# A change to a kernel

A Trainium2 kernel in Tile for eight cores. Each change is traced through the code before it is run; then its result is given, and at the end why.

## The inputs

From the reference program:

~~~python
kernel_name = 'mk_xattn_ffn_d1_seqx_r8_b61e9e'
~~~

The reference program's inputs, by name, type and shape, before any split over the cores:

~~~text
x: bfloat16 [64, 128, 128]
ctx_1024: bfloat16 [64, 120, 128]
L0_xattn_wq: bfloat16 [128, 128]
L0_xattn_bq: bfloat16 [128]
L0_xattn_wk: bfloat16 [128, 128]
L0_xattn_bk: bfloat16 [128]
L0_xattn_wv: bfloat16 [128, 128]
L0_xattn_bv: bfloat16 [128]
L0_xattn_wo: bfloat16 [128, 128]
L0_xattn_bo: bfloat16 [128]
L0_ffn_gate_w: bfloat16 [8, 128]
L0_ffn_expert_bias: bfloat16 [8]
L0_ffn_w1: bfloat16 [8, 128, 352]
L0_ffn_w2: bfloat16 [8, 352, 128]
L0_ffn_w3: bfloat16 [8, 128, 352]
~~~

## The kernel

This version passes the check below. Lines that stand in the diff are not repeated here, as marked.

~~~python
import concourse.bass as bass
import concourse.tile as tile
from concourse import mybir
from concourse.masks import make_identity
F32 = mybir.dt.float32
BF16 = mybir.dt.bfloat16
I32 = mybir.dt.int32
U32 = mybir.dt.uint32
ALU = mybir.AluOpType
ACTF = mybir.ActivationFunctionType
AX = mybir.AxisListType
_AXES = ("core_a", "core_b", "hbm")
def input_shard_spec():
    return {"x": (_AXES, None, None), "ctx_1024": (_AXES, None, None)}
def kernel(tc, ins, outs):
    nc = tc.nc
    S, K, D, H, E, HID = 128, 120, 128, 16, 8, 352
    G = 4
    HP = 384
    W = 258
    out = outs[0]
    with (
        tc.sbuf_pool(name="const", bufs=1) as const,
        tc.sbuf_pool(name="work", bufs=4) as work,
        tc.sbuf_pool(name="probs", bufs=4) as probs,
        tc.psum_pool(name="ps_s", bufs=2) as ps_s,
        tc.psum_pool(name="ps", bufs=3) as ps,
        tc.psum_pool(name="ps_o", bufs=1) as ps_o,
        tc.sbuf_pool(name="moe", bufs=8) as moe,
    ):
        xv = ins["x"].rearrange("(g b) s d -> g (b s) d", g=G).rearrange("g (p i) d -> p g i d", i=2)
        cv = ins["ctx_1024"].rearrange("(g b) s d -> g (b s) d", g=G).rearrange("g (p i) d -> p g i d", i=2)
        xt = const.tile([S, G, 2, D], BF16, name="xt")
        ct = const.tile([K, G, 2, D], BF16, name="ct")
        wraw = const.tile([D, 4, D], BF16, name="wraw")
        brows = const.tile([1, 4, D], BF16, name="brows")
        gw = const.tile([E, D], BF16, name="gw")
        ebias = const.tile([128, E], F32, name="ebias")
        eb8 = const.tile([E, E], BF16, name="eb8")
        ebc = const.tile([E, 1], BF16, name="ebc")
        w1 = const.tile([D, E, HP], BF16, name="w1")
        w3 = const.tile([D, E, HP], BF16, name="w3")
        w2 = const.tile([128, E, 3, D], BF16, name="w2")
        nc.sync.dma_start(out=xt[:, 0], in_=xv[:, 0])
        nc.scalar.dma_start(out=ct[:, 0], in_=cv[:, 0])
        nc.sync.dma_start(out=wraw[:, 0, :], in_=ins["L0_xattn_wq"][:, :])
        nc.scalar.dma_start(out=wraw[:, 1, :], in_=ins["L0_xattn_wk"][:, :])
        nc.sync.dma_start(out=brows[:, 0, :], in_=ins["L0_xattn_bq"][:].unsqueeze(0))
        nc.scalar.dma_start(out=brows[:, 1, :], in_=ins["L0_xattn_bk"][:].unsqueeze(0))
        nc.sync.dma_start(out=eb8[:], in_=ins["L0_ffn_expert_bias"][:].partition_broadcast(E))
        nc.sync.dma_start(out=ebc[:], in_=ins["L0_ffn_expert_bias"][:].unsqueeze(1))
        nc.sync.dma_start(out=wraw[:, 2, :], in_=ins["L0_xattn_wv"][:, :])
        nc.sync.dma_start(out=xt[:, 1:4], in_=xv[:, 1:4])
        nc.sync.dma_start(out=ct[:, 1:4], in_=cv[:, 1:4])
        nc.sync.dma_start(out=wraw[:, 3, :], in_=ins["L0_xattn_wo"][:, :])
# ... lines 56 to 107 stand in the diff
                one = bass.ds(e, 1)
                nc.sync.dma_start(out=w1[:, p : p + 1, 0:HID], in_=ins["L0_ffn_w1"][one].rearrange("e d h -> d e h"))
                nc.sync.dma_start(out=w3[:, p : p + 1, 0:HID], in_=ins["L0_ffn_w3"][one].rearrange("e d h -> d e h"))
                w2e = ins["L0_ffn_w2"][one]
                nc.sync.dma_start(
# ... lines 113 to 282 stand in the diff
            top = work.tile([S, C, 8], F32, name="top")
            idx = work.tile([S, C, 8], U32, name="idx")
            for c in range(C):
                nc.vector.max(top[:, c, :], sb[:, c, :])
            for c in range(C):
                nc.vector.max_index(idx[:, c, :], top[:, c, :], sb[:, c, :])
# ... lines 289 to 314 stand in the diff
        def shaped(ap, e, c):
            v = ap[:, 0:W] if e < 4 else ap[:, W - 1 :: -1]
            return v.shape_from_register(shp[(c % 4) * 8 + e])
        T = [dict() for _ in range(8)]
        def onehot(c):
            g, i = c // 2, c % 2
            O = T[c]["O"] = moe.tile([S, 2, 256], BF16, name="O")
            x2s = T[c]["x2s"] = moe.tile([S, 2, D], BF16, name="x2s")
            nc.gpsimd.tensor_tensor(
                x2s[:],
                x2[g][:, i, :].unsqueeze(1).to_broadcast([S, 2, D]),
                sel_s[c // 4][:, c % 4, :].unsqueeze(2).to_broadcast([S, 2, D]),
                ALU.mult,
            )
            for j in range(2):
                nc.vector.tensor_scalar(O[:, j, :], io256[:], pos[c // 4][:, c % 4, j : j + 1], None, ALU.is_equal)
        def gather(c):
            O, x2s = T[c]["O"], T[c]["x2s"]
            xp = ps.tile([D, 256], F32, name="xp", tag="p")
            for j in range(2):
                nc.tensor.matmul(xp[:], x2s[:, j, :], O[:, j, :], start=(j == 0), stop=(j == 1))
            nc.scalar.copy(xs_b[c][:, 1 : W - 1], xp[:])
        def scatter_matrix(c):
            O = T[c]["O"]
            sp = ps.tile([128, 2, S], F32, name="scp", tag="p")
            for k in range(2):
                for j in range(2):
                    nc.tensor.matmul(sp[:, k, :], O[:, j, 128 * k : 128 * k + 128], ident[:], start=(j == 0), stop=(j == 1))
            Sm = T[c]["Sm"] = moe.tile([128, 2, S], BF16, name="Sm")
            nc.vector.tensor_copy(Sm[:], sp[:])
        def widths(c):
            nc.tensor.load(pe_regs, wid[c // 4][0:1, c % 4, :])
            for q in range(2):
                step = 1 if q == 0 else -1
                nc.tensor.move_shape(
                    [shp[(c % 4) * 8 + 4 * q + k] for k in range(4)], [[(step, pe_regs[4 * q + k])] for k in range(4)]
                )
        def up(c, t):
            hp = T[c][t] = ps_s.tile([128, 2, 512], F32, name="hp", tag="sp")
            for k, w in enumerate((w1, w3)):
                for e in ORDER:
                    nc.tensor.matmul(
                        shaped(hp[:, k], e, c), w[:, e, 128 * t : 128 * t + 128], shaped(xs_b[c], e, c),
                        start=True, stop=True, skip_group_check=True,
                    )
        def silu(c, t):
            a = T[c]["a", t] = moe.tile([128, 256], BF16, name="a")
            return nc.scalar.activation(a[:], T[c][t][:, 0, 1 : W - 1], ACTF.Silu)
        def mul(c, t):
            nc.vector.tensor_tensor(hT_b[c][:, t, 1 : W - 1], T[c]["a", t][:], T[c][t][:, 1, 1 : W - 1], ALU.mult)
        def down(c):
            yp = T[c]["yp"] = ps_o.tile([D, 512], F32, name="yp", tag="op")
            for e in ORDER:
                for t in range(3):
                    nc.tensor.matmul(
                        shaped(yp, e, c), w2[:, e, t, :], shaped(hT_b[c][:, t], e, c),
                        start=(t == 0), stop=(t == 2), skip_group_check=True,
                    )
        def y_rows(c):
            yT = T[c]["yT"] = moe.tile([D, 256], BF16, name="yT")
            nc.scalar.copy(yT[:], T[c]["yp"][:, 1 : W - 1])
        def y_transpose(c):
            ytp = ps.tile([128, 2, D], BF16, name="ytp", tag="p")
            for k in range(2):
                nc.tensor.transpose(ytp[:, k, :], T[c]["yT"][:, 128 * k : 128 * k + 128], ident[:])
            y = T[c]["y"] = moe.tile([128, 2, D], BF16, name="y")
            nc.vector.tensor_copy(y[:], ytp[:])
        def combine(c):
            g, i = c // 2, c % 2
            rp = ps.tile([S, D], F32, name="rp", tag="p")
# ... lines 385 to 467 stand in the diff
~~~

## The check

Each version is built for the chip and then run in the instruction-level simulator with its race detector on. The run must end, and the outputs must be finite and agree with the reference within bounds. A version can fail by a data race, a semaphore race, a deadlock, NaN or inf, wrong values, a read of memory that it has not written, or a refusal by the build. The simulator fills memory that was never written with NaN and refuses most reads of bytes that still belong to an earlier tile. Tile gives a tile its slot at its first write; tiles of one tag take their slots in the order in which the code first writes them, while other ready work may be reordered; a deadlock over slots is found when the kernel is built.

## Change 1, to the kernel above

~~~diff
--- before.py
+++ after.py
@@ -56,52 +56,101 @@
         nc.sync.dma_start(out=brows[:, 2, :], in_=ins["L0_xattn_bv"][:].unsqueeze(0))
         nc.sync.dma_start(out=brows[:, 3, :], in_=ins["L0_xattn_bo"][:].unsqueeze(0))
         nc.sync.dma_start(out=gw[:], in_=ins["L0_ffn_gate_w"][:, :])
-        nc.scalar.preload_act_table(ACTF.Exp)
         nhalf = const.tile([128, 8], F32, name="nhalf")
-        nc.vector.memset(nhalf[:], -0.5)
         ones1 = const.tile([1, 128], BF16, name="ones1")
-        nc.vector.memset(ones1[:], 1.0)
         ones = const.tile([128, 128], BF16, name="ones")
-        nc.vector.memset(ones[:], 1.0)
         ident = const.tile([128, 128], BF16, name="ident")
-        make_identity(nc, ident[:])
         mask4 = const.tile([128, 4], F32, name="mask4")
-        nc.vector.tensor_reduce(
-            mask4[:], ident[:].rearrange("p (g j d) -> p j g d", g=4, j=4), axis=AX.XY, op=ALU.add
-        )
         va = [const.tile([K, 2, H, 9], BF16, name=f"va{g}") for g in range(G)]
-        for g in range(G):
-            nc.vector.memset(va[g][:, :, :, 8:9], 1.0)
         permT = const.tile([E, E], BF16, name="permT")
         order_i = const.tile([1, E], I32, name="order_i")
         ebb = const.tile([E, 128], BF16, name="ebb")
-        def expert_order():
-            lt = const.tile([E, E], F32, name="lt")
+        lt = const.tile([E, E], F32, name="lt")
+        ecol = const.tile([E, 1], F32, name="ecol")
+        ecb = const.tile([E, 1], BF16, name="ecb")
+        place = const.tile([E, E], F32, name="place")
+        own = const.tile([E, 1], F32, name="own")
+        gt = const.tile([E, E], F32, name="gt")
+        eq = const.tile([E, E], F32, name="eq")
+        rank = const.tile([E, 1], F32, name="rank")
+        wT = [const.tile([D, D], BF16, name=f"wT{i}") for i in range(4)]
+        bias_f = const.tile([D, 2], F32, name="bias_f")
+        gT = const.tile([D, E], BF16, name="gT")
+        xtb = const.tile([S, 2 * G, D], F32, name="xtb")
+        bb = const.tile([S, D], F32, name="bb")
+        brow = const.tile([1, D], BF16, name="brow")
+        bvb = const.tile([D, 1], BF16, name="bvb")
+        xh = [const.tile([S, 2, D], BF16, name=f"xh{g}") for g in range(G)]
+        qm = [const.tile([D, 4, 2, S], BF16, name=f"qm{g}") for g in range(G)]
+        kT = [const.tile([D, 2, K], BF16, name=f"kT{g}") for g in range(G)]
+        x1 = [const.tile([S, 2, D], F32, name=f"x1_{g}") for g in range(G)]
+        x2 = [const.tile([S, 2, D], BF16, name=f"x2_{g}") for g in range(G)]
+        x2T = [const.tile([D, 2, S], BF16, name=f"x2T_{g}") for g in range(G)]
+        tri = const.tile([128, 128], BF16, name="tri")
+        io8 = const.tile([128, E], F32, name="io8")
+        io256 = const.tile([128, 256], BF16, name="io256")
+        xs_b = [const.tile([D, W], BF16, name=f"xs{c}") for c in range(8)]
+        hT_b = [const.tile([128, 3, W], BF16, name=f"hT{c}") for c in range(8)]
+        pos = [const.tile([S, 4, 2], F32, name=f"pos{h}") for h in range(2)]
+        sel_s = [const.tile([S, 4, 2], F32, name=f"sel{h}") for h in range(2)]
+        wid = [const.tile([1, 4, 8], I32, name=f"wid{h}") for h in range(2)]
+        res = [const.tile([S, 2, D], BF16, name=f"res{g}") for g in range(G)]
+        every = [const.tile([S, 8, 2 * D], BF16, name=f"every{g}") for g in range(G)]
+        ov = out.rearrange("(r g b) s d -> r g (b s) d", r=8, g=G).rearrange("r g (p i) d -> p g r (i d)", i=2)
+        sc = 1.0 / (8.0 ** 0.5)
+        steps = []
+        def at(t, fn, *args):
+            steps.append((t, len(steps), fn, args))
+        def dve(t, name, *args, **kw):
+            at(t, lambda: getattr(nc.vector, name)(*args, **kw))
+        def pool(t, name, *args, **kw):
+            at(t, lambda: getattr(nc.gpsimd, name)(*args, **kw))
+        nc.scalar.preload_act_table(ACTF.Exp)
+        dve(8.6, "memset", nhalf[:], -0.5)
+        dve(8.6, "memset", ones1[:], 1.0)
+        dve(8.6, "memset", ones[:], 1.0)
+        for g in range(G):
+            dve(8.7, "memset", va[g][:, :, :, 8:9], 1.0)
+        at(8.6, lambda: make_identity(nc, ident[:]))
+        dve(11.6, "tensor_reduce", mask4[:], ident[:].rearrange("p (g j d) -> p j g d", g=4, j=4), axis=AX.XY, op=ALU.add)
+        def late_constants():
+            kw = dict(channel_multiplier=0, allow_small_or_imprecise_dtypes=True)
             nc.gpsimd.memset(lt[:], 1.0)
             nc.gpsimd.affine_select(
                 out=lt[:], in_=lt[:], compare_op=ALU.is_gt, fill=0.0, base=0, pattern=[[-1, E]], channel_multiplier=1
             )
-            ecol = const.tile([E, 1], F32, name="ecol")
             nc.gpsimd.iota(ecol[:], pattern=[[0, 1]], base=0, channel_multiplier=1, allow_small_or_imprecise_dtypes=True)
-            ecb = const.tile([E, 1], BF16, name="ecb")
+            nc.gpsimd.iota(place[:, 0:4], pattern=[[-2, 4]], base=6, **kw)
+            nc.gpsimd.iota(place[:, 4:8], pattern=[[2, 4]], base=1, **kw)
+        def later_constants():
+            kw = dict(channel_multiplier=0, allow_small_or_imprecise_dtypes=True)
+            nc.gpsimd.memset(tri[:], 1.0)
+            nc.gpsimd.affine_select(
+                out=tri[:], in_=tri[:], compare_op=ALU.is_gt, fill=0.0, base=0, pattern=[[1, 128]], channel_multiplier=-1
+            )
+            nc.gpsimd.iota(io8[:], pattern=[[1, E]], base=0, **kw)
+            nc.gpsimd.iota(io256[:], pattern=[[1, 256]], base=0, **kw)
+            nc.gpsimd.memset(w1[:, :, HID:HP], 0.0)
+            nc.gpsimd.memset(w3[:, :, HID:HP], 0.0)
+            nc.gpsimd.memset(w2[96:128, :, 2, :], 0.0)
+            for c in range(8):
+                nc.gpsimd.memset(xs_b[c][:, 0 : W : W - 1], 0.0)
+                nc.gpsimd.memset(hT_b[c][:, :, 0 : W : W - 1], 0.0)
+        at(12.9, late_constants)
+        at(23.0, later_constants)
+        def expert_order():
             nc.vector.tensor_copy(ecb[:], ecol[:])
-            place = const.tile([E, E], F32, name="place")
-            nc.gpsimd.iota(place[:, 0:4], pattern=[[-2, 4]], base=6, channel_multiplier=0, allow_small_or_imprecise_dtypes=True)
-            nc.gpsimd.iota(place[:, 4:8], pattern=[[2, 4]], base=1, channel_multiplier=0, allow_small_or_imprecise_dtypes=True)
-            own = const.tile([E, 1], F32, name="own")
             nc.vector.tensor_copy(own[:], ebc[:])
-            gt = const.tile([E, E], F32, name="gt")
             nc.vector.tensor_scalar(gt[:], eb8[:], own[:], None, ALU.is_gt)
-            eq = const.tile([E, E], F32, name="eq")
             nc.vector.scalar_tensor_tensor(eq[:], eb8[:], own[:], lt[:], ALU.is_equal, ALU.mult)
             nc.vector.tensor_tensor(gt[:], gt[:], eq[:], ALU.add)
-            rank = const.tile([E, 1], F32, name="rank")
             nc.vector.tensor_reduce(rank[:], gt[:], axis=AX.X, op=ALU.add)
             nc.vector.tensor_scalar(permT[:], place[:], rank[:], None, ALU.is_equal)
             nc.vector.tensor_copy(ebb[:], ebc[:].to_broadcast([E, 128]))
-            orp = ps_o.tile([1, E], F32, name="orp", tag="op")
-            nc.tensor.matmul(orp[:], ecb[:], permT[:], start=True, stop=True)
-            nc.vector.tensor_copy(order_i[:], orp[:])
+        X = {}
+        def order_mm():
+            X["orp"] = ps.tile([1, E], F32, name="orp", tag="p")
+            nc.tensor.matmul(X["orp"][:], ecb[:], permT[:], start=True, stop=True)
         def expert_loads():
             for p in (3, 4, 2, 5, 1, 6, 0, 7):
                 e = nc.sync.value_load(order_i[0:1, p : p + 1], min_val=0, max_val=E - 1)
@@ -113,170 +162,212 @@
                     out=w2[:, p, 0:2, :], in_=w2e[:, 0:256, :].rearrange("e (t h) d -> h (e t) d", t=2)
                 )
                 nc.sync.dma_start(out=w2[:96, p : p + 1, 2, :], in_=w2e[:, 256:HID, :].rearrange("e h d -> h e d"))
-        def layernorm(src, dst, nm, eng=nc.vector):
-            st = work.tile([128, 2, 6], F32, name="st_" + nm)
-            mv = work.tile([128, 2, 2], F32, name="mv_" + nm)
-            rs = work.tile([128, 2], F32, name="rs_" + nm)
+        at(15.45, expert_order)
+        at(17.6, order_mm)
+        at(17.8, lambda: nc.vector.tensor_copy(order_i[:], X["orp"][:]))
+        at(17.9, expert_loads)
+        def weight_pe(i):
+            X["wtp", i] = ps.tile([D, D], BF16, name="wtp", tag="p")
+            nc.tensor.transpose(X["wtp", i][:], wraw[:, i, :], ident[:])
+        def weight(i, t, eng):
+            at(t, weight_pe, i)
+            at(t + 0.4, lambda: eng(wT[i][:], X["wtp", i][:]))
+        def bias_pe():
+            X["bp"] = ps.tile([D, 2], F32, name="bp", tag="p")
+            for i in range(2):
+                nc.tensor.matmul(X["bp"][:, i : i + 1], brows[:, i, :], ones1[:, 0:1], start=True, stop=True)
+        weight(1, 12.4, nc.scalar.copy)
+        at(12.5, bias_pe)
+        at(12.7, lambda: nc.vector.tensor_copy(bias_f[:], X["bp"][:]))
+        weight(0, 12.55, nc.vector.tensor_copy)
+        weight(2, 14.0, nc.scalar.copy)
+        weight(3, 21.0, nc.scalar.copy)
+        def gate_pe():
+            X["gtp"] = ps.tile([D, 2, E], F32, name="gtp", tag="p")
+            nc.tensor.matmul(X["gtp"][:, 0, :], gw[:], permT[:], start=True, stop=True)
+            nc.tensor.matmul(X["gtp"][:, 1, :], ebb[:], permT[:], start=True, stop=True)
+        def gate_dve():
+            nc.vector.tensor_copy(gT[:], X["gtp"][:, 0, :])
+            nc.vector.tensor_copy(ebias[:], X["gtp"][:, 1, :])
+        def bv_pe():
+            X["bvp"] = ps.tile([D, 1], F32, name="bvp", tag="p")
+            nc.tensor.matmul(X["bvp"][:], brows[:, 2, :], ones1[:, 0:1], start=True, stop=True)
+        def br_pe():
+            X["brp"] = ps.tile([1, D], F32, name="brp", tag="p")
+            nc.tensor.matmul(X["brp"][:], bvb[:], wT[3][:], start=True, stop=True)
+        def bb_pe():
+            X["bbp"] = ps.tile([S, D], F32, name="bbp", tag="p")
+            nc.tensor.matmul(X["bbp"][:], ones1[:], brow[:], start=True, stop=True)
+        def residual(g):
+            xf = xt[:].rearrange("p g i d -> p (g i) d")
+            nc.gpsimd.tensor_tensor(
+                xtb[:, 2 * g : 2 * g + 2], xf[:, 2 * g : 2 * g + 2], bb[:].unsqueeze(1).to_broadcast([S, 2, D]), ALU.add
+            )
+        at(27.5, gate_pe)
+        at(27.8, gate_dve)
+        at(20.9, bv_pe)
+        at(21.1, lambda: nc.vector.tensor_copy(bvb[:], X["bvp"][:]))
+        at(21.7, br_pe)
+        at(21.9, lambda: nc.vector.tensor_tensor(brow[:], X["brp"][:], brows[:, 3, :], ALU.add))
+        at(22.2, bb_pe)
+        at(22.4, lambda: nc.vector.tensor_copy(bb[:], X["bbp"][:]))
+        for g in range(G):
+            at(22.7 + (0, 0.1, 6, 7)[g], residual, g)
+        def norm_stats(key, src):
+            st = work.tile([128, 2, 6], F32, name="st")
+            mv = X["mv", key] = work.tile([128, 2, 2], F32, name="mv")
+            rs = X["rs", key] = work.tile([128, 2], F32, name="rs")
             for i in range(2):
                 nc.vector.bn_stats(st[:, i, :], src[:, i, :])
+            for i in range(2):
                 nc.vector.bn_aggr(mv[:, i, :], st[:, i, :])
             nc.vector.tensor_scalar(rs[:], mv[:, :, 1], 1e-5, None, ALU.add)
+        def norm_pow(key):
+            rs = X["rs", key]
             nc.gpsimd.tensor_tensor(rs[:], rs[:], nhalf[:, 0:2], ALU.pow)
+        def norm_apply(key, src, dst, eng):
+            mv, rs = X["mv", key], X["rs", key]
             for i in range(2):
                 eng.tensor_scalar(dst[:, i, :], src[:, i, :], mv[:, i, 0:1], rs[:, i : i + 1], ALU.subtract, ALU.mult)
-        xh = [const.tile([S, 2, D], BF16, name=f"xh{g}") for g in range(G)]
-        layernorm(xt[:, 0], xh[0], "a")
-        wT = [const.tile([D, D], BF16, name=f"wT{i}") for i in range(4)]
-        def transpose_weight(i, evac):
-            wtp = ps.tile([D, D], BF16, name="wtp", tag="p")
-            nc.tensor.transpose(wtp[:], wraw[:, i, :], ident[:])
-            evac(wT[i][:], wtp[:])
-        bias_f = const.tile([D, 2], F32, name="bias_f")
-        transpose_weight(0, nc.vector.tensor_copy)
-        bp = ps_o.tile([D, 2], F32, name="bp", tag="op")
-        for i in range(2):
-            nc.tensor.matmul(bp[:, i : i + 1], brows[:, i, :], ones1[:, 0:1], start=True, stop=True)
-        nc.vector.tensor_copy(bias_f[:], bp[:])
-        transpose_weight(1, nc.scalar.copy)
-        transpose_weight(2, nc.scalar.copy)
-        gT = const.tile([D, E], BF16, name="gT")
-        xtb = const.tile([S, 2 * G, D], F32, name="xtb")
-        bb = const.tile([S, D], F32, name="bb")
-        brow = const.tile([1, D], BF16, name="brow")
-        bvb = const.tile([D, 1], BF16, name="bvb")
-        def late_weights():
-            transpose_weight(3, nc.scalar.copy)
-            gtp = ps.tile([D, E], F32, name="gtp", tag="p")
-            nc.tensor.matmul(gtp[:], gw[:], permT[:], start=True, stop=True)
-            nc.vector.tensor_copy(gT[:], gtp[:])
-            ebp = ps.tile([128, E], F32, name="ebp", tag="p")
-            nc.tensor.matmul(ebp[:], ebb[:], permT[:], start=True, stop=True)
-            nc.vector.tensor_copy(ebias[:], ebp[:])
-            bvp = ps.tile([D, 1], F32, name="bvp", tag="p")
-            nc.tensor.matmul(bvp[:], brows[:, 2, :], ones1[:, 0:1], start=True, stop=True)
-            nc.vector.tensor_copy(bvb[:], bvp[:])
-            brp = ps.tile([1, D], F32, name="brp", tag="p")
-            nc.tensor.matmul(brp[:], bvb[:], wT[3][:], start=True, stop=True)
-            nc.vector.tensor_tensor(brow[:], brp[:], brows[:, 3, :], ALU.add)
-            bbp = ps.tile([S, D], F32, name="bbp", tag="p")
-            nc.tensor.matmul(bbp[:], ones1[:], brow[:], start=True, stop=True)
-            nc.vector.tensor_copy(bb[:], bbp[:])
-            xf = xt[:].rearrange("p g i d -> p (g i) d")
-            for g in range(G):
-                nc.gpsimd.tensor_tensor(
-                    xtb[:, 2 * g : 2 * g + 2], xf[:, 2 * g : 2 * g + 2], bb[:].unsqueeze(1).to_broadcast([S, 2, D]), ALU.add
+        def ctx_pe(g):
+            X["ctp", g] = ps.tile([D, 2, S], BF16, name="ctp", tag="p")
+            for i in range(2):
+                nc.tensor.transpose(X["ctp", g][:, i, 0:K], ct[:, g, i, :], ident[:K, :K])
+        def ctx_act(g):
+            X["cT", g] = work.tile([D, 2, 2, 60], BF16, name="cT")
+            nc.scalar.copy(
+                X["cT", g][:].rearrange("d b i q -> d i b q"),
+                X["ctp", g][:, :, 0:K].rearrange("d i (b q) -> d i b q", b=2),
+            )
+        def k_pe(g):
+            X["kp", g] = ps.tile([D, 2, K], F32, name="kp", tag="p")
+            nc.tensor.matmul(X["kp", g][:], wT[1][:], X["cT", g][:], start=True, stop=True)
+        def k_act(g):
+            nc.scalar.activation(kT[g][:], X["kp", g][:], ACTF.Identity, bias=bias_f[:, 1:2])
+        def v_pe(g):
+            X["vp", g] = ps.tile([K, 2, D], F32, name="vp", tag="p")
+            for b in range(2):
+                nc.tensor.matmul(
+                    X["vp", g][:, b, :], X["cT", g][:, b].rearrange("d i q -> d (i q)"), wT[2][:], start=True, stop=True
                 )
-        qm = [const.tile([D, 4, 2, S], BF16, name=f"qm{g}") for g in range(G)]
-        kT = [const.tile([D, 2, K], BF16, name=f"kT{g}") for g in range(G)]
-        sc = 1.0 / (8.0 ** 0.5)
-        def project(g):
+        def v_act(g):
+            nc.scalar.copy(va[g][:, :, :, 0:8], X["vp", g][:].rearrange("k b (h d) -> k b h d", h=H))
+        def x_pe(g):
+            X["xtp", g] = ps.tile([D, 2, S], BF16, name="xtp", tag="p")
+            for i in range(2):
+                nc.tensor.transpose(X["xtp", g][:, i, :], xh[g][:, i, :], ident[:])
+        def x_dve(g):
+            X["xhT", g] = work.tile([D, 2, 2, 64], BF16, name="xhT")
+            nc.vector.tensor_copy(
+                X["xhT", g][:].rearrange("d b i q -> d i b q"), X["xtp", g][:].rearrange("d i (b q) -> d i b q", b=2)
+            )
+        def q_pe(g):
+            X["qp", g] = ps.tile([D, 2, S], F32, name="qp", tag="p")
+            nc.tensor.matmul(X["qp", g][:], wT[0][:], X["xhT", g][:], start=True, stop=True)
+        def q_dve(g):
+            X["qT", g] = work.tile([D, 2, S], BF16, name="qT")
+            nc.vector.tensor_scalar(X["qT", g][:], X["qp", g][:], bias_f[:, 0:1], sc, ALU.add, ALU.mult)
+        def q_mask(g):
+            for j in range(4):
+                nc.vector.tensor_scalar(qm[g][:, j], X["qT", g][:], mask4[:, j : j + 1], None, ALU.mult)
+        def norm1(g, t):
+            at(t, norm_stats, ("a", g), xt[:, g])
+            at(t + 0.8, norm_pow, ("a", g))
             if g:
-                layernorm(xt[:, g], xh[g], "a", nc.gpsimd)
-            tp2 = ps.tile([D, 2, S], BF16, name="ctp", tag="p")
-            for i in range(2):
-                nc.tensor.transpose(tp2[:, i, 0:K], ct[:, g, i, :], ident[:K, :K])
-            cT = work.tile([D, 2, 2, 60], BF16, name="cT")
-            nc.scalar.copy(
-                cT[:].rearrange("d b i q -> d i b q"), tp2[:, :, 0:K].rearrange("d i (b q) -> d i b q", b=2)
-            )
-            kp = ps.tile([D, 2, K], F32, name="kp", tag="p")
-            nc.tensor.matmul(kp[:], wT[1][:], cT[:], start=True, stop=True)
-            nc.scalar.activation(kT[g][:], kp[:], ACTF.Identity, bias=bias_f[:, 1:2])
-            tp = ps.tile([D, 2, S], BF16, name="xtp", tag="p")
-            for i in range(2):
-                nc.tensor.transpose(tp[:, i, :], xh[g][:, i, :], ident[:])
-            xhT = work.tile([D, 2, 2, 64], BF16, name="xhT")
-            nc.vector.tensor_copy(
-                xhT[:].rearrange("d b i q -> d i b q"), tp[:].rearrange("d i (b q) -> d i b q", b=2)
-            )
-            qp = ps.tile([D, 2, S], F32, name="qp", tag="p")
-            nc.tensor.matmul(qp[:], wT[0][:], xhT[:], start=True, stop=True)
-            qT = work.tile([D, 2, S], BF16, name="qT")
-            nc.vector.tensor_scalar(qT[:], qp[:], bias_f[:, 0:1], sc, ALU.add, ALU.mult)
-            for j in range(4):
-                nc.vector.tensor_scalar(qm[g][:, j], qT[:], mask4[:, j : j + 1], None, ALU.mult)
-            vp = ps.tile([K, 2, D], F32, name="vp", tag="p")
-            for b in range(2):
-                nc.tensor.matmul(vp[:, b, :], cT[:, b].rearrange("d i q -> d (i q)"), wT[2][:], start=True, stop=True)
-            nc.scalar.copy(va[g][:, :, :, 0:8], vp[:].rearrange("k b (h d) -> k b h d", h=H))
-        x1 = [const.tile([S, 2, D], F32, name=f"x1_{g}") for g in range(G)]
-        x2 = [const.tile([S, 2, D], BF16, name=f"x2_{g}") for g in range(G)]
-        x2T = [const.tile([D, 2, S], BF16, name=f"x2T_{g}") for g in range(G)]
-        last = {}
-        def attend(g, batches=(0, 1)):
-            if 0 in batches:
-                ops[g] = ps_o.tile([S, 2, H, 9], F32, name="op", tag="op")
-            op = ops[g]
-            for b in batches:
-                for half in range(2):
-                    sp = ps_s.tile([K, 2, 4, S], F32, name="sp")
-                    for g2 in range(2):
-                        r = 32 * (2 * half + g2)
-                        last["pe"] = nc.tensor.matmul(
-                            sp[:, g2], kT[g][r : r + 32, b, :], qm[g][r : r + 32, :, b, :], start=True, stop=True
-                        )
-                    pt = probs.tile([K, 2, 4, S], BF16, name="pt")
-                    last["act"] = nc.scalar.activation(pt[:], sp[:], ACTF.Exp)
-                    for g2 in range(2):
-                        for j in range(4):
-                            h = 4 * (2 * half + g2) + j
-                            nc.tensor.matmul(op[:, b, h, :], pt[:, g2, j, :], va[g][:, b, h, :], start=True, stop=True)
-        def finish(g, op):
+                at(t + 1.6, norm_apply, ("a", g), xt[:, g], xh[g], nc.gpsimd)
+            else:
+                at(t + 1.6, norm_apply, ("a", g), xt[:, g], xh[g], nc.vector)
+        def project(g, tk, tq):
+            at(tk, ctx_pe, g)
+            at(tk + 0.3, ctx_act, g)
+            at(tk + 0.75, k_pe, g)
+            at(tk + 0.8, v_pe, g)
+            at(tk + 1.1, k_act, g)
+            at(tk + 1.15, v_act, g)
+            at(tq, x_pe, g)
+            at(tq + 0.3, x_dve, g)
+            at(tq + 0.6, q_pe, g)
+            at(tq + 0.9, q_dve, g)
+            at(tq + 1.3, q_mask, g)
+        def score_pe(g, b, half):
+            sp = X["sp", g, b, half] = ps_s.tile([K, 2, 4, S], F32, name="sp")
+            for g2 in range(2):
+                r = 32 * (2 * half + g2)
+                nc.tensor.matmul(sp[:, g2], kT[g][r : r + 32, b, :], qm[g][r : r + 32, :, b, :], start=True, stop=True)
+        def score_act(g, b, half):
+            pt = X["pt", g, b, half] = probs.tile([K, 2, 4, S], BF16, name="pt")
+            nc.scalar.activation(pt[:], X["sp", g, b, half][:], ACTF.Exp)
+        def value_pe(g, b, half):
+            if b == 0 and half == 0:
+                X["op", g] = ps_o.tile([S, 2, H, 9], F32, name="op", tag="op")
+            pt = X["pt", g, b, half]
+            for g2 in range(2):
+                for j in range(4):
+                    h = 4 * (2 * half + g2) + j
+                    nc.tensor.matmul(X["op", g][:, b, h, :], pt[:, g2, j, :], va[g][:, b, h, :], start=True, stop=True)
+        def attend(n, t):
+            g, b, half = n // 4, (n // 2) % 2, n % 2
+            at(t - 0.6, score_pe, g, b, half)
+            at(t, score_act, g, b, half)
+            at(t + 1.05, value_pe, g, b, half)
+        def o_dve(g):
+            op = X["op", g]
             rc = work.tile([S, 2, H, 1], F32, name="rc")
             nc.vector.reciprocal(rc[:], op[:, :, :, 8:9])
-            on = work.tile([S, 2, H, 8], BF16, name="on")
-            nc.vector.tensor_tensor(on[:], op[:, :, :, 0:8], rc[:].to_broadcast([S, 2, H, 8]), ALU.mult)
-            otp = ps.tile([D, 2, S], BF16, name="otp", tag="p")
+            X["on", g] = work.tile([S, 2, H, 8], BF16, name="on")
+            nc.vector.tensor_tensor(X["on", g][:], op[:, :, :, 0:8], rc[:].to_broadcast([S, 2, H, 8]), ALU.mult)
+        def o_pe(g):
+            X["otp", g] = ps.tile([D, 2, S], BF16, name="otp", tag="p")
             for b in range(2):
-                nc.tensor.transpose(otp[:, b, :], on[:, b].rearrange("s h d -> s (h d)"), ident[:])
-            oT = work.tile([D, 2, 2, 64], BF16, name="oT")
+                nc.tensor.transpose(X["otp", g][:, b, :], X["on", g][:, b].rearrange("s h d -> s (h d)"), ident[:])
+        def oT_dve(g):
+            X["oT", g] = work.tile([D, 2, 2, 64], BF16, name="oT")
             nc.vector.tensor_copy(
-                oT[:].rearrange("d i b q -> d b i q"), otp[:].rearrange("d b (i q) -> d b i q", i=2)
-            )
-            ap_ = ps.tile([S, 2, D], F32, name="ap_", tag="p")
-            for i in range(2):
-                nc.tensor.matmul(ap_[:, i, :], oT[:, i].rearrange("d b q -> d (b q)"), wT[3][:], start=True, stop=True)
-            nc.vector.tensor_tensor(x1[g][:], ap_[:], xtb[:, 2 * g : 2 * g + 2], ALU.add)
-            layernorm(x1[g], x2[g], "b")
-            tp = ps.tile([D, 2, S], BF16, name="x2tp", tag="p")
-            for i in range(2):
-                nc.tensor.transpose(tp[:, i, :], x2[g][:, i, :], ident[:])
-            nc.vector.tensor_copy(x2T[g][:], tp[:])
-        tri = const.tile([128, 128], BF16, name="tri")
-        io8 = const.tile([128, E], F32, name="io8")
-        io256 = const.tile([128, 256], BF16, name="io256")
-        xs_b = [const.tile([D, W], BF16, name=f"xs{c}") for c in range(8)]
-        hT_b = [const.tile([128, 3, W], BF16, name=f"hT{c}") for c in range(8)]
-        def late_constants():
-            nc.gpsimd.memset(tri[:], 1.0)
-            nc.gpsimd.affine_select(
-                out=tri[:], in_=tri[:], compare_op=ALU.is_gt, fill=0.0, base=0, pattern=[[1, 128]], channel_multiplier=-1
-            )
-            nc.gpsimd.iota(io8[:], pattern=[[1, E]], base=0, channel_multiplier=0, allow_small_or_imprecise_dtypes=True)
-            nc.gpsimd.iota(io256[:], pattern=[[1, 256]], base=0, channel_multiplier=0, allow_small_or_imprecise_dtypes=True)
-            nc.gpsimd.memset(w1[:, :, HID:HP], 0.0)
-            nc.gpsimd.memset(w3[:, :, HID:HP], 0.0)
-            nc.gpsimd.memset(w2[96:128, :, 2, :], 0.0)
-            for c in range(8):
-                nc.gpsimd.memset(xs_b[c][:, 0 : W : W - 1], 0.0)
-                nc.gpsimd.memset(hT_b[c][:, :, 0 : W : W - 1], 0.0)
-        pos = [const.tile([S, 4, 2], F32, name=f"pos{h}") for h in range(2)]
-        sel_s = [const.tile([S, 4, 2], F32, name=f"sel{h}") for h in range(2)]
-        wid = [const.tile([1, 4, 8], I32, name=f"wid{h}") for h in range(2)]
-        def route(h):
-            C = 4
-            lp = ps.tile([S, C, E], F32, name="lp", tag="p")
+                X["oT", g][:].rearrange("d i b q -> d b i q"), X["otp", g][:].rearrange("d b (i q) -> d b i q", i=2)
+            )
+        def wo_pe(g):
+            X["ap", g] = ps.tile([S, 2, D], F32, name="ap_", tag="p")
+            for i in range(2):
+                nc.tensor.matmul(
+                    X["ap", g][:, i, :], X["oT", g][:, i].rearrange("d b q -> d (b q)"), wT[3][:], start=True, stop=True
+                )
+        def x1_dve(g):
+            nc.vector.tensor_tensor(x1[g][:], X["ap", g][:], xtb[:, 2 * g : 2 * g + 2], ALU.add)
+        def x2_pe(g):
+            X["x2tp", g] = ps.tile([D, 2, S], BF16, name="x2tp", tag="p")
+            for i in range(2):
+                nc.tensor.transpose(X["x2tp", g][:, i, :], x2[g][:, i, :], ident[:])
+        def x2_dve(g):
+            nc.vector.tensor_copy(x2T[g][:], X["x2tp", g][:])
+        def finish(g, t):
+            at(t, o_dve, g)
+            at(t + 0.9, o_pe, g)
+            at(t + 1.2, oT_dve, g)
+            at(t + 1.5, wo_pe, g)
+            at(t + 1.9, x1_dve, g)
+            at(t + 2.4, norm_stats, ("b", g), x1[g])
+            at(t + 3.1, norm_pow, ("b", g))
+            at(t + 3.9, norm_apply, ("b", g), x1[g], x2[g], nc.vector)
+            at(t + 4.5, x2_pe, g)
+            at(t + 4.9, x2_dve, g)
+        C = 4
+        def gate_logits(h):
+            X["lp", h] = ps.tile([S, C, E], F32, name="lp", tag="p")
             for c in range(C):
-                nc.tensor.matmul(lp[:, c, :], x2T[2 * h + c // 2][:, c % 2, :], gT[:], start=True, stop=True)
+                nc.tensor.matmul(X["lp", h][:, c, :], x2T[2 * h + c // 2][:, c % 2, :], gT[:], start=True, stop=True)
+        def gate_max(h):
             mx = work.tile([S, C, 1], F32, name="mx")
-            nc.vector.tensor_reduce(mx[:], lp[:], axis=AX.X, op=ALU.max)
-            le = work.tile([S, C, E], F32, name="le")
-            nc.vector.tensor_tensor(le[:], lp[:], mx[:].to_broadcast([S, C, E]), ALU.subtract)
-            nc.scalar.activation(le[:], le[:], ACTF.Exp)
+            nc.vector.tensor_reduce(mx[:], X["lp", h][:], axis=AX.X, op=ALU.max)
+            X["le", h] = work.tile([S, C, E], F32, name="le")
+            nc.vector.tensor_tensor(X["le", h][:], X["lp", h][:], mx[:].to_broadcast([S, C, E]), ALU.subtract)
+        def gate_exp(h):
+            nc.scalar.activation(X["le", h][:], X["le", h][:], ACTF.Exp)
+        def gate_top(h):
+            le = X["le", h]
             sm = work.tile([S, C, 1], F32, name="sm")
             nc.vector.tensor_reduce(sm[:], le[:], axis=AX.X, op=ALU.add)
             nc.vector.reciprocal(sm[:], sm[:])
-            scr = work.tile([S, C, 1, E], F32, name="scr")
+            scr = X["scr", h] = work.tile([S, C, 1, E], F32, name="scr")
             nc.vector.tensor_tensor(scr[:, :, 0, :], le[:], sm[:].to_broadcast([S, C, E]), ALU.mult)
             sb = work.tile([S, C, E], F32, name="sb")
             nc.vector.tensor_tensor(sb[:], scr[:, :, 0, :], ebias[:].unsqueeze(1).to_broadcast([S, C, E]), ALU.add)
@@ -289,26 +380,38 @@
             idf = work.tile([S, C, 2, 1], F32, name="idf")
             nc.vector.tensor_copy(idf[:, :, :, 0], idx[:, :, 0:2])
             iob = io8[:].unsqueeze(1).unsqueeze(1).to_broadcast([S, C, 2, E])
-            M = work.tile([S, C, 2, E], BF16, name="M")
+            L = X["L", h] = work.tile([S, C, 2, E], BF16, name="L")
+            nc.vector.tensor_tensor(L[:], iob, idf[:].to_broadcast([S, C, 2, E]), ALU.is_gt)
+            M = X["M", h] = work.tile([S, C, 2, E], BF16, name="M")
             nc.vector.tensor_tensor(M[:], iob, idf[:].to_broadcast([S, C, 2, E]), ALU.is_equal)
-            L = work.tile([S, C, 2, E], BF16, name="L")
-            nc.vector.tensor_tensor(L[:], iob, idf[:].to_broadcast([S, C, 2, E]), ALU.is_gt)
-            pp = ps.tile([S, C, E], F32, name="pp", tag="p")
-            st = ps.tile([S, C, E], F32, name="stp", tag="p")
+        def gate_count(h):
+            M, L = X["M", h], X["L", h]
+            pp = X["pp", h] = ps.tile([S, 2, C, E], F32, name="pp", tag="p")
             for j in range(2):
-                nc.tensor.matmul(st[:], ones[:], L[:, :, j, :], start=(j == 0), stop=(j == 1))
+                nc.tensor.matmul(pp[:, 1], ones[:], L[:, :, j, :], start=(j == 0), stop=(j == 1))
             for j in range(2):
-                nc.tensor.matmul(pp[:], ones[:], L[:, :, j, :], start=(j == 0), stop=False)
+                nc.tensor.matmul(pp[:, 0], ones[:], L[:, :, j, :], start=(j == 0), stop=False)
             for j in range(2):
-                nc.tensor.matmul(pp[:], tri[:], M[:, :, j, :], start=False, stop=(j == 1))
-            nc.vector.tensor_scalar(wid[h][:, :, 0:4], st[0:1, :, 1:5], 1.0, None, ALU.add)
-            nc.vector.tensor_scalar(wid[h][:, :, 4:8], st[0:1, :, 4:8], -1.0, 257.0, ALU.mult, ALU.add)
+                nc.tensor.matmul(pp[:, 0], tri[:], M[:, :, j, :], start=False, stop=(j == 1))
+        def gate_score(h):
+            tmp2 = work.tile([S, C, 2, E], F32, name="tmp2")
+            nc.vector.tensor_tensor(tmp2[:], X["M", h][:], X["scr", h][:].to_broadcast([S, C, 2, E]), ALU.mult)
+            nc.vector.tensor_reduce(sel_s[h][:].unsqueeze(3), tmp2[:], axis=AX.X, op=ALU.add)
+        def gate_place(h):
+            pp = X["pp", h]
             tmp = work.tile([S, C, 2, E], F32, name="tmp")
-            nc.vector.tensor_tensor(tmp[:], M[:], pp[:].unsqueeze(2).to_broadcast([S, C, 2, E]), ALU.mult)
+            nc.vector.tensor_tensor(tmp[:], X["M", h][:], pp[:, 0].unsqueeze(2).to_broadcast([S, C, 2, E]), ALU.mult)
             nc.vector.tensor_reduce(pos[h][:].unsqueeze(3), tmp[:], axis=AX.X, op=ALU.add)
-            tmp2 = work.tile([S, C, 2, E], F32, name="tmp2")
-            nc.vector.tensor_tensor(tmp2[:], M[:], scr[:].to_broadcast([S, C, 2, E]), ALU.mult)
-            nc.vector.tensor_reduce(sel_s[h][:].unsqueeze(3), tmp2[:], axis=AX.X, op=ALU.add)
+            nc.vector.tensor_scalar(wid[h][:, :, 0:4], pp[0:1, 1, :, 1:5], 1.0, None, ALU.add)
+            nc.vector.tensor_scalar(wid[h][:, :, 4:8], pp[0:1, 1, :, 4:8], -1.0, 257.0, ALU.mult, ALU.add)
+        def route(h, t):
+            at(t, gate_logits, h)
+            at(t + 0.2, gate_max, h)
+            at(t + 0.6, gate_exp, h)
+            at(t + 0.8, gate_top, h)
+            at(t + 3.0, gate_count, h)
+            at(t + 3.05, gate_score, h)
+            at(t + 3.3, gate_place, h)
         pe_regs = [nc.tensor.alloc_register(f"wreg{i}") for i in range(8)]
         shp = [nc.tensor.shape_register(i) for i in range(32)]
         ORDER = (3, 2, 1, 0, 4, 5, 6, 7)
@@ -385,83 +488,56 @@
             for k in range(2):
                 nc.tensor.matmul(rp[:], T[c]["Sm"][:, k, :], T[c]["y"][:, k, :], start=(k == 0), stop=(k == 1))
             nc.vector.tensor_tensor(res[g][:, i, :], rp[:], x1[g][:, i, :], ALU.add)
-        res = [const.tile([S, 2, D], BF16, name=f"res{g}") for g in range(G)]
-        ops = {}
-        with tc.block(schedule_with_timeline_sim=True):
-            project(0)
-            attend(0, (0,))
-            project(1)
-            expert_order()
-            expert_loads()
-            attend(0, (1,))
-            late_weights()
-            project(2)
-            attend(1, (0,))
-            late_constants()
-            finish(0, ops[0])
-            attend(1, (1,))
-            project(3)
-            attend(2, (0,))
-            finish(1, ops[1])
-            attend(2, (1,))
-            route(0)
-            attend(3, (0,))
-            attend(3, (1,))
-            finish(2, ops[2])
-            onehot(0)
-            onehot(1)
-            finish(3, ops[3])
-            gather(0)
-            scatter_matrix(0)
-            gather(1)
-            scatter_matrix(1)
-            route(1)
-            with tc.manual_schedule(
-                engines={mybir.EngineType.PE, mybir.EngineType.Activation, mybir.EngineType.DVE, mybir.EngineType.Pool}
-            ):
-                widths(0)
-                widths(1)
-                onehot(2)
-                for c in range(9):
-                    if c < 8:
-                        up(c, 0)
-                        s_ = silu(c, 0)
-                        if c == 0:
-                            tc.add_manual_dep(
-                                s_.ins, last["act"].ins.name,
-                                mybir.DependencyInfo(mybir.DependencyClass.NoSync, mybir.DependencyReason.DATA),
-                                reason="one table switch",
-                            )
-                        mul(c, 0)
-                    if c:
-                        down(c - 1)
-                        y_rows(c - 1)
-                    if c < 8:
-                        up(c, 1)
-                        silu(c, 1)
-                    if c:
-                        y_transpose(c - 1)
-                    if c < 8:
-                        mul(c, 1)
-                    if c + 2 < 8:
-                        scatter_matrix(c + 2)
-                    if c < 8:
-                        up(c, 2)
-                        silu(c, 2)
-                        mul(c, 2)
-                    if c:
-                        combine(c - 1)
-                    if c + 2 < 8:
-                        gather(c + 2)
-                        widths(c + 2)
-                    if c + 3 < 8:
-                        onehot(c + 3)
-        ov = out.rearrange("(r g b) s d -> r g (b s) d", r=8, g=G).rearrange("r g (p i) d -> p g r (i d)", i=2)
-        every = [const.tile([S, 8, 2 * D], BF16, name=f"every{g}") for g in range(G)]
-        with tc.collective(replica_groups=[list(range(8))], shared_outs=[t[:] for t in every], sems=G) as cc:
-            for g in range(G):
+        norm1(0, 10.9)
+        project(0, 13.0, 13.3)
+        norm1(1, 15.9)
+        norm1(2, 16.6)
+        norm1(3, 18.7)
+        project(1, 14.9, 17.9)
+        project(2, 20.4, 21.4)
+        project(3, 25.0, 25.4)
+        for n in range(16):
+            attend(n, 15.9 + 4.6 * (n // 4) + 1.12 * (n % 4))
+        finish(0, 21.5)
+        finish(1, 26.6)
+        finish(2, 31.0)
+        route(0, 32.3)
+        finish(3, 35.4)
+        route(1, 40.5)
+        cc_ = tc.collective(replica_groups=[list(range(8))], shared_outs=[t[:] for t in every], sems=G)
+        with cc_ as cc:
+            def send(g):
                 cc.remote_dma_broadcast_einops(
                     every[g][:], res[g][:].rearrange("s i d -> s (i d)"), remote_sem=cc.sems[g], repeat="R p f -> S p R f"
                 )
                 cc.wait_inc(cc.sems[g], 16, acquire=[every[g][:]])
                 nc.sync.dma_start(out=ov[:, g], in_=every[g][:])
+            M0, PER = 37.0, 4.0
+            for c in range(8):
+                t = M0 + PER * c
+                if c < 2:
+                    at(36.0 + 0.3 * c, onehot, c)
+                    at(36.4 + 0.3 * c, gather, c)
+                    at(36.5 + 0.3 * c, scatter_matrix, c)
+                    at(36.6 + 0.3 * c, widths, c)
+                else:
+                    at(t - 2 * PER + 0.2 - (PER if c > 2 else 0) + (2 if c == 4 else 0), onehot, c)
+                    at(t - 2 * PER + 2.3, scatter_matrix, c)
+                    at(t - 2 * PER + 3.6, gather, c)
+                    at(t - 2 * PER + 3.7, widths, c)
+                for k in range(3):
+                    u = t + (0, 1.7, 2.6)[k]
+                    at(u, up, c, k)
+                    at(u + 0.7, silu, c, k)
+                    at(u + 1.1, mul, c, k)
+                at(t + PER + 0.7, down, c)
+                at(t + PER + 1.75, y_rows, c)
+                at(t + PER + 2.25, y_transpose, c)
+                at(t + PER + 3.5, combine, c)
+                if c % 2:
+                    at(t + PER + 3.6, send, c // 2)
+            with tc.manual_schedule(
+                engines={mybir.EngineType.PE, mybir.EngineType.Activation, mybir.EngineType.DVE, mybir.EngineType.Pool}
+            ):
+                for _, _, fn, args in sorted(steps, key=lambda s: s[:2]):
+                    fn(*args)
~~~

### Trace

1. The diff, hunk by hunk.
 - Hunk 1 (constants): all `const.tile` calls move to the top. Work is recorded by `at(t, fn, ...)` in `steps`. `expert_order` is split, and its `orp` moves from `ps_o` tag "op" to `ps` tag "p".
 - Hunk 2: weight transposes, bias, gate, projection, attention, finish and route become small functions with times. Tiles pass through `X`. `ps` has 3 slots, `ps_s` 2, `ps_o` 1.
 - Hunk 3: `st` and `pp` merge into one PSUM tile `[S, 2, C, E]`; `L` comes before `M`.
 - Hunk 4: the block with the timeline simulation is replaced by one `manual_schedule` over four engines, run from `sorted(steps, key=lambda s: s[:2])`. The sends move into the same list.

2. What order does the code now write? `sorted` goes by time, then by index, and each `fn(*args)` emits its instructions at that place. Dependencies follow this emission order: a read emitted before the only write of its bytes has no producer to wait for. Every read therefore needs a writer with a smaller time.

3. The earliest constants. `nhalf`, `ones1`, `ones` and `make_identity` are at 8.6, the `va` ones at 8.7. `mask4` reads `ident` at 11.6, and `norm_pow` for group 0 reads `nhalf` at 10.9 + 0.8 = 11.7. `late_constants` at 12.9 writes `lt`, `ecol` and `place`, and `expert_order` reads them at 15.45. These are in order.

4. Weights. `weight(1, 12.4, ...)` writes `wT[1]` at 12.8, and `weight(0, 12.55, ...)` writes `wT[0]` at 12.95. `weight(2, 14.0, nc.scalar.copy)` transposes at 14.0 and, by `at(t + 0.4, ...)`, writes `wT[2]` at 14.4. `weight(3, 21.0, ...)` writes `wT[3]` at 21.4.

5. Who reads them first? `project(0, 13.0, 13.3)` gives `ctx_pe` 13.0, `ctx_act` 13.3, `k_pe` 13.75, `v_pe` 13.8, `k_act` 14.1, `v_act` 14.15, `x_pe` 13.3, `q_pe` 13.9, `q_dve` 14.2 and `q_mask` 14.6.
 - `k_pe` reads `wT[1]`: 12.8 is before 13.75.
 - `q_pe` reads `wT[0]`: 12.95 is before 13.9.
 - `v_pe` has `X["cT", g][:, b].rearrange("d i q -> d (i q)"), wT[2][:]` and is emitted at 13.8, while `wT[2]` is first written at 14.4.

6. Does some other line fill `wT[2]` earlier? Only `eng(wT[i][:], X["wtp", i][:])` writes it, and the transpose itself stands at 14.0, behind `v_pe` on TensorE. TensorE's matmuls run in program order, so the transpose cannot overtake. The two matmuls of `v_pe(0)` read a tile that has no write before them. This holds on every schedule, because PE is among the `manual_schedule` engines.

7. Does it become a deadlock instead? In emission order the copy at 14.4 is a write after a read, so it waits for `v_pe`, and `v_pe` waits for nothing about `wT[2]`. A cycle would arise only if a read waits for the slot that the later write would take. The code does not show that rule, so this stays a lesser possibility.

8. Other consumers. `v_pe(1)` is at 14.9 + 0.8 = 15.7, after 14.4. `wT[3]` at 21.4 precedes `br_pe` 21.7 and `wo_pe(0)` 23.0. `bvb` 21.1, `brow` 21.9, `bb` 22.4 and the residuals 22.7, 22.8, 28.7, 29.7 all precede `x1_dve` at 23.4, 28.5, 32.9, 37.3.

9. Slots of tag "p" near the start: `kp` 13.75, `vp` 13.8, `qp` 13.9, `wtp` 14.0. The fourth needs the slot of `kp`, freed by `k_act` at 14.1. That waits only for `k_pe`, already on the queue, and ACT has only earlier work before it. No cycle here.

10. The single slot of `ps_o`. `op` of group 2 is first written at 25.1 + 1.05 = 26.15, before `o_dve(1)` is emitted at 26.6. Could DVE stand behind PE work later than 26.15? DVE in between has `q_dve(3)` at 26.3 (its `q_pe` is at 26.0) and `x2_dve(0)` at 26.4 (its `x2_pe` is at 26.0). Both producers precede 26.15, so DVE gets through. Group 3 is written at 30.75 with `o_dve(2)` at 31.0; nothing on DVE between needs later PE work. `yp` of chunk 0 at 41.7 follows `o_dve(3)` at 35.4.

11. Scores: `score_pe` first runs at 15.3, 19.9, 24.5 and 29.1 for the four groups. `q_mask` is at 14.6, 19.2, 22.7 and 26.7. In order.

12. Routing. `route(0, 32.3)` ends in `gate_place` at 35.6, and `onehot(0)` is at 36.0. `route(1, 40.5)` has `gate_score` at 43.55, writing `sel_s[1]`, and `gate_place` at 43.8, writing `pos[1]`. For c = 4, t = 37 + 16 = 53, so `onehot(4)` is at 53 − 8 + 0.2 − 4 + 2 = 43.2. It reads `sel_s[c // 4]` and `pos[c // 4]`, index 1, ahead of both writes. This is a second read before its writer, on the same kind of ground; c = 5 at 45.2 is late enough, and c = 3 at 37.2 uses index 0.

13. The merged `pp` tile: `pp[:, 1]` and `pp[:, 0]` are 128 bytes each in one bank. The group for index 1 ends before the group for index 0 starts, in order on PE. By the Trainium skill's PSUM page, a later `first_mm` clears bits, not data, so the finished sums of index 1 stay. This place is sound.

14. Weighing. The first fault met is `v_pe(0)` reading `wT[2]` at 13.8 against its first write at 14.4, certain on every schedule; `onehot(4)` would follow. The memory is unwritten at that read, so the forecast is a read of never-written memory. NaN in later values, a build refusal or a slot deadlock are the other forms it could take.

Verdict before the run: it reads memory that it has not written, or goes out of bounds (chance of passing: 4 in 100).

### Result

The version read memory that it had not written, or went out of bounds.

~~~text
concourse.bass_interp.WorkerFailure: Worker process crashed during simulation: 1 (exit code 1), 2 (exit code 1), 3 (exit code 1), 4 (exit code 1), 5 (exit code 1), 6 (exit code 1), 7 (exit code 1), 8 (exit code 1)
Worker 1 raised RuntimeError: Attempt to read data for sbuf tensor wT2_163 (id: 39) accessed memory that's uninitialized
(The other workers' errors are in this exception's `raised`, and on stderr.)
~~~

## Trying a fix

Steps 5 and 6 found it: "wT2_163" in the message is `wT[2]`, filled at 14.4 but read by `v_pe(0)` at 13.8. Step 12 names the same slip in `onehot(4)`, at 43.2 before `sel_s[1]` and `pos[1]`. Each needs its writer emitted first.

~~~diff
--- before.py
+++ after.py
@@ -181,5 +181,5 @@
         at(12.7, lambda: nc.vector.tensor_copy(bias_f[:], X["bp"][:]))
         weight(0, 12.55, nc.vector.tensor_copy)
-        weight(2, 14.0, nc.scalar.copy)
+        weight(2, 13.2, nc.scalar.copy)
         weight(3, 21.0, nc.scalar.copy)
         def gate_pe():
@@ -522,5 +522,5 @@
                     at(36.6 + 0.3 * c, widths, c)
                 else:
-                    at(t - 2 * PER + 0.2 - (PER if c > 2 else 0) + (2 if c == 4 else 0), onehot, c)
+                    at(t - 2 * PER + 0.2 - (PER if c > 2 else 0) + (3 if c == 4 else 0), onehot, c)
                     at(t - 2 * PER + 2.3, scatter_matrix, c)
                     at(t - 2 * PER + 3.6, gather, c)
~~~

`wT[2]` is now written at 13.6, before 13.8, and `onehot(4)` stands at 44.2, after 43.8 and before `scatter_matrix(4)` at 47.3. In tag "p" the new order is `ctp`, `wtp`, `xtp`, `kp`; `ctx_act` at 13.3 frees the slot that `kp` takes, so three slots suffice. The remaining risk is a fault behind the first read, most likely in the sends now placed inside the manual schedule. A pass is the likelier result. Chance of passing: 78 in 100.

The patched version passed the check.

The run confirms that with both edits the check passes; the patched version was not run on a chip. The patch cures the read of `wT[2]` by placing its writer first and keeps the timed list whole. The `onehot(4)` edit was not tested alone, so its need rests on the times in the code. Raising the offset of `v_pe` in `project` until group 0 stands after 14.4, with `v_act` behind it, would be another place to mend.

## Why change 1 failed

Tile builds dependencies from the accesses already traced. A read emitted before the only write of its bytes gets no wait on that write; the later write waits for the read instead. The same rule covers `onehot(4)`. Before the change, `transpose_weight(2, nc.scalar.copy)` stood ahead of `project(0)`.

A chip would be harmed too: by the code, the value projection of group 0 would use whatever SBUF held (not run).

The trace in hindsight. The forecast was right. Steps 4 to 6 decided it. Step 12 also recounts correctly: c = 5 stands at 37 + 20 − 8 + 0.2 − 4 = 45.2, after 43.8. The last sentence of step 2 is too strict: at equal times a writer with the smaller index also comes first, and the input loads are emitted before the list runs. In step 9, `k_act` also reads `bias_f`, written at 12.7, so it does not wait only for `k_pe`; that write stands earlier, and the conclusion holds.

The result settles the doubt of step 7: the program was built and simulated, so no slot deadlock came first. It also supports steps 9 and 10, because a deadlock over slots is found when the kernel is built, and the failing version was built. The patched version does not test step 9, because its `wtp` of weight 2 comes at 13.2, ahead of `kp`, `vp` and `qp` of group 0. The early read in `onehot(4)` was never reported by a run, since the first fault ended the simulation and the patched version has 44.2.

To carry over. When straight-line code becomes a list sorted by hand-set times, compute for each read, offsets included, whether the writes of the bytes it needs are emitted before it, by a smaller time or, at equal times, a smaller index, because Tile orders a read only behind writes already emitted. The first write of a tile is enough only where it covers those bytes: `va` gets its ones at 8.7 and its values in `v_act`.
